# A change to a kernel

A Trainium2 kernel in raw Bass. Each change is traced through the code before it is run; then its result is given, and at the end why.

## The inputs

From the reference program:

~~~python
kernel_name = 'mk_adj_preln_d1_adj_1024_ce7db2'
_drawn_inputs = setup_inputs
def setup_inputs(seed: int = 0):
    np.random.seed(seed)
    _w = jnp.asarray
    def _rec_inputs():
        import jax
        import jax.numpy as jnp
        _gk = jax.random.key(seed)
        x = -0.0003929 + 0.9999 * jax.random.normal(jax.random.fold_in(_gk, 1), (32, 512, 1024), jnp.float32)
        _w = (1.0 + jnp.arange(512, dtype=jnp.float32)) ** -0.5
        _w = _w / _w.mean()
        _pij = jnp.clip(0.0078125 * _w[:, None] * _w[None, :], 0.0, 1.0)
        _a = jax.random.uniform(jax.random.fold_in(_gk, 2), (512, 512)) < _pij
        _a = jnp.logical_or(_a, jnp.swapaxes(_a, -1, -2))
        _a = jnp.logical_or(_a, jnp.eye(512, dtype=bool))
        _af = _a.astype(jnp.float32)
        _af = _af * jax.random.uniform(jax.random.fold_in(_gk, 3), (512, 512), jnp.float32, 0.05, 0.198159)
        adj = _af
        return x, adj
    x, adj = _rec_inputs()
    def _L0_gnn_setup():
        import jax, jax.numpy as jnp
        import numpy as np
        NEG_SLOPE = 0.01
        key = jax.random.key(seed)
        k1, k2, k3, k4, k5 = jax.random.split(key, 5)
        B, C, N, O = (32, 512, 1024, 512)
        x = jax.random.normal(k1, (B, C, N), dtype=jnp.float32)
        wq = jax.random.normal(k2, (C,), dtype=jnp.float32) * (1.0 / np.sqrt(C))
        wk = jax.random.normal(k3, (C,), dtype=jnp.float32) * (1.0 / np.sqrt(C))
        wm = jax.random.normal(k4, (O, C), dtype=jnp.float32) * (1.0 / np.sqrt(C))
        bm = jax.random.normal(k5, (O,), dtype=jnp.float32) * 0.01
        return {'x': x, 'wq': wq, 'wk': wk, 'wm': wm, 'bm': bm}
    _L0_gnn_all = _L0_gnn_setup()
    _L0_gnn_in = {k: v for k, v in _L0_gnn_all.items() if k in ('wq', 'wk', 'bm', )}
    del _L0_gnn_all
    return {
        "x": x,
        "adj": adj,
        "L0_gnn_wq": _L0_gnn_in["wq"],
        "L0_gnn_wk": _L0_gnn_in["wk"],
        "L0_gnn_bm": _L0_gnn_in["bm"],
    }
def setup_inputs(seed=0):
    import zlib
    import numpy as np
    out = dict(_drawn_inputs(seed))
    spreads = {}
    factors = {'L0_gnn_wq': 8.0, 'L0_gnn_wk': 8.0, 'L0_gnn_bm': 6.631}
    for name, (base, spread) in spreads.items():
        noise = np.random.default_rng([zlib.crc32(name.encode()), seed]).standard_normal(out[name].shape)
        drawn = base * np.exp(spread * noise) if base else spread * noise
        out[name] = jnp.asarray(drawn.astype(out[name].dtype))
    for name, factor in factors.items():
        out[name] = (out[name] * factor).astype(out[name].dtype)
    return out
~~~

## The kernel

This version passes the check below. Parts that the changes do not touch are left out, as marked.

~~~python
from contextlib import ExitStack
import concourse.bass as bass
from concourse import mybir
F32 = mybir.dt.float32
F16 = mybir.dt.float16
I32 = mybir.dt.int32
ALU = mybir.AluOpType
ACT = mybir.ActivationFunctionType
AX = mybir.AxisListType
P = 128
H_SCALE = 2.0 ** 10
P_SCALE = 2.0 ** 15
V_BITS = 2.0 ** 9
# ... lines 14 to 16 left out
NEWTON = 3
RATIO_CAP = 80.0
def gnn_layer(nc, x, adj, wq, wk, bm, out):
    B, C, N = x.shape
    O = adj.shape[0]
    CT, NT, OT = C // P, N // P, O // P
    HALF = N // 2
    U = 2 * OT
    G = 2 * NT
    RING = 3
    MIX = 4
    assert C == O == 512 and HALF == 512 and B % 2 == 0 and B >= 8
    PAIRS = B // 2 - 1
    with ExitStack() as ctx:
        def sb(name, shape, dt=F32):
            return ctx.enter_context(nc.sbuf_tensor(name, shape, dt))
        def bank(name):
            return ctx.enter_context(nc.psum_tensor(name, [P, 512], F32))
        def sem(name):
            return ctx.enter_context(nc.semaphore(name))
        xs = sb("xs", [P, CT, N])
# ... lines 38 to 45 stand in the diff
        den_row = sb("den_row", [P, 2, N])
        den_out = sb("den_out", [P, N])
        y = sb("y", [P, 2, HALF])
        res = sb("res", [P, U, HALF])
        wmT_hi = sb("wmT_hi", [P, CT, O], F16)
        wmT_lo = sb("wmT_lo", [P, CT, O], F16)
        wm_nat = sb("wm_nat", [P, OT, C])
        wqk = sb("wqk", [P, CT, 4], F16)
        ident = sb("ident", [P, P])
        bias_o = sb("bias_o", [P, OT])
# ... lines 56 to 61 stand in the diff
        rows = sb("rows", [P, OT + 2])
        pow2 = sb("pow2", [P, OT + 2])
        inv2 = sb("inv2", [P, OT + 2])
        stats = sb("stats", [P, CT, 2, 6])
        moments = sb("moments", [P, CT, 2])
        var_eps = sb("var_eps", [P, CT])
# ... lines 68 to 70 left out
        ln_scale = sb("ln_scale", [P, 2, CT])
        ln_shift = sb("ln_shift", [P, 2, CT])
# ... lines 73 to 79 left out
        den_part = sb("den_part", [P, 2, NT])
        den = sb("den", [P, NT])
        ab_col = sb("ab_col", [P, 2, NT])
        den_dram = nc.dram_tensor("den_rows", (2, P, NT), F32, kind="Internal").ap()
        ab_dram = nc.dram_tensor("ab_rows", (2, NT, P), F32, kind="Internal").ap()
        mix = [bank(f"mix{i}") for i in range(MIX)]
# ... lines 86 to 97 stand in the diff
        s_su = sem("scaling_chain")
        s_wqk = sem("wqk_ready")
        s_wm = sem("wm_scaled")
        s_wt = sem("wmT_transposed")
        s_wh = sem("wmT_hi_ready")
        s_wl = sem("wmT_lo_ready")
        s_ln = sem("ln_chain")
        s_hhi = sem("h_hi_ready")
        s_h32 = sem("h32_ready")
        s_hlo = sem("h_split")
        s_qk = sem("qk_done")
        s_qc = sem("q_chain")
        s_qmT = sem("qmax_spread")
        s_exp = sem("exponentials")
        s_dw = sem("den_rows_written")
        s_dr = sem("den_rows_loaded")
# ... lines 114 to 119 stand in the diff
        s_plo = sem("p_lo_ready")
        s_v = sem("v_psum_done")
        s_vhi = sem("v_hi_ready")
        s_vlo = [sem(f"v_split_{i}") for i in range(2)]
        s_acc = sem("unit_accumulated")
        s_y = [sem(f"relu_done_{i}") for i in range(2)]
        s_add = sem("unit_finished")
        s_st = [sem(f"stored_{k}") for k in range(U)]
# ... lines 128 to 133 stand in the diff
            if not (isinstance(value, int) and value <= 0):
                eng.wait_ge(semaphore, value)
        first, second = (0, 0), (0, 1)
        LN_OPS = 3 + 3 * NEWTON + 2 + 1
        Q_OPS = 9
        DEN_PARTS = 2
        DEN_LEN = N // DEN_PARTS
        D_OPS = NT * DEN_PARTS + 3
# ... lines 142 to 151 stand in the diff
            def load_residual(b, k):
                wait(sp, s_st[k], cnt(b, 16, 0))
                sp.dma_start(res[:, k, :], tile_of(x, b, k)).then_inc(s_xr[k], 16)
            def store(b, k):
                sp.wait_ge(s_add, cnt(b, U, k + 1))
                sp.dma_start(tile_of(out, b, k), res[:, k, :]).then_inc(s_st[k], 16)
            def write_den_rows(b):
                sp.wait_ge(s_exp, cnt(b, 2, 1))
                with nc.allow_non_contiguous_dma(reason="8 floats per partition and row"):
                    sp.dma_start(den_dram.rearrange("r p t -> p r t"), cols[:, b[1], 0:2, :]).then_inc(s_dw, 16)
            def load_den_rows(b):
                sp.wait_ge(s_dw, cnt(b, 16, 16))
                sp.dma_start(den_row[:, :, :].rearrange("p r n -> p (r n)"),
                             den_dram.rearrange("r p t -> (r p t)").partition_broadcast(P)).then_inc(s_dr, 16)
            def write_ab_rows(b):
                sp.wait_ge(s_dn, cnt(b, D_OPS, D_OPS))
# ... lines 168 to 195 stand in the diff
                store(b, 0)
                for k in range(1, U):
                    store(b, k)
                    if one:
                        load_residual(nxt(b), k - 1)
                        if k == 3:
                            write_ab_rows(nxt(b))
                        if k == 4:
                            load_ab_rows(nxt(b))
                    if three and k == 6:
                        for c in range(CT):
                            load_x(nxt(b, 3), c)
                if one:
                    load_residual(nxt(b), U - 1)
                if two:
                    write_den_rows(nxt(b, 2))
                    load_den_rows(nxt(b, 2))
            period((0, 0), True, True, True)
            period((0, 1), True, True, True)
            with sp.Fori(1, PAIRS - 1) as i:
                period((i, 0), True, True, True)
                period((i, 1), True, True, True)
            period((PAIRS - 1, 0), True, True, True)
            period((PAIRS - 1, 1), True, True, False)
            period((PAIRS, 0), True, False, False)
            period((PAIRS, 1), False, False, False)
            for k in range(U):
                sp.wait_ge(s_st[k], 16 * B)
        @block.tensor
# ... lines 225 to 236 stand in the diff
                    for ct in range(CT):
                        for part, hp in enumerate((h_hi, h_lo)):
                            mm = pe.matmul(qk_ps[:, nt, :], hp[:, b[1], ct, nt * P:(nt + 1) * P], wqk[:, ct, :],
                                           start=(ct == 0 and part == 0), stop=(ct == CT - 1 and part == 1))
                mm.then_inc(s_qk, 1)
            def spread_qmax(b):
# ... lines 243 to 250 stand in the diff
                for ct in range(CT):
                    hi, lo = h_hi[:, b[1], ct, nodes], h_lo[:, b[1], ct, nodes]
                    pe.matmul(ps[:, :], hi, wmT_hi[:, ct, :], start=(ct == 0), stop=False)
# ... lines 254 to 286 stand in the diff
            spread_qmax(first)
            pe.wait_ge(s_wl, CT)
# ... lines 289 to 295 stand in the diff
                period((i, 0), True, True)
                period((i, 1), True, True)
            period((PAIRS, 0), True, False)
# ... lines 299 to 306 stand in the diff
                act.wait_ge(s_w, 16)
                for ot in range(OT):
                    act.activation(scrap_wm[:, ot, :], wm_nat[:, ot, :], ACT.Abs,
                                   accum_out=rows[:, ot:ot + 1]).then_inc(s_abs, 1)
            def weights_upper():
# ... lines 312 to 327 stand in the diff
                act.activation(cols[:, b[1], 2, :], logs[:, 2, :], ACT.Exp, scale=1.0 - LEAK).then_inc(s_exp, 1)
            def leak(b, t):
                hf, nt = divmod(t, NT)
                if t == 0:
                    act.wait_ge(s_ar, cnt(b, 16, 16))
                    act.wait_ge(s_exp, cnt(b, 2, 1))
                wait(act, s_plo, cnt(b, G, t - RING + 1 if t >= RING else 0))
                act.activation(ring[t % RING][:, :], ab_row[:, 1, hf * HALF:(hf + 1) * HALF], ACT.Copy,
                               scale=cols[:, b[1], 1, nt:nt + 1]).then_inc(s_lk, 1)
            def p_upper(b, t):
                hf, nt = divmod(t, NT)
                act.wait_ge(s_p, cnt(b, G, t + 1))
                if nt == 0:
                    wait(act, s_acc, cnt(b, U, OT * (hf + 1) - U))
# ... lines 342 to 348 stand in the diff
                act.wait_ge(s_acc, cnt(b, U, k + 1))
# ... lines 350 to 365 stand in the diff
                for nt in range(NT):
                    p_upper(b, NT + nt)
                    if nt < NT - 2:
                        leak(b, NT + nt + 2)
                    if nt == 2:
                        relu(b, 0)
                    if nt == 4:
                        relu(b, 1)
                    if nt == 6:
                        relu(b, 2)
                relu(b, 3)
# ... lines 377 to 409 stand in the diff
                period((i, 0), True, True)
                period((i, 1), True, True)
            period((PAIRS, 0), True, False)
            period((PAIRS, 1), False, False)
        @block.vector
        def _(dve):
            def scaled_weights():
                n = [0]
                def link(ins):
                    n[0] += 1
# ... lines 420 to 425 stand in the diff
                link(dve.reciprocal(inv2[:, :], pow2[:, :]))
                for i in range(2):
                    dve.tensor_scalar(wqk_col[:, i, :], wqk_col[:, i, :], inv2[:, OT + i:OT + i + 1], Q_BITS,
                                      ALU.mult, ALU.mult).then_inc(s_su, 1)
                dve.tensor_scalar(unscale_o[:, :], pow2[:, 0:OT], 1.0 / (V_BITS * P_SCALE), None,
                                  ALU.mult).then_inc(s_su, 1)
                dve.tensor_scalar(unscale_q[:, :], pow2[:, OT:OT + 2], 1.0 / (Q_BITS * H_SCALE), None,
                                  ALU.mult).then_inc(s_su, 1)
                n[0] += 4
                dve.wait_ge(s_su, n[0])
                hi = wqk[:, :, :].rearrange("p t (i s) -> p s i t", s=2)
                link(dve.tensor_copy(hi[:, 0], wqk_col[:, :, :]))
                dve.tensor_tensor(hi[:, 1], wqk_col[:, :, :], hi[:, 0], ALU.subtract).then_inc(s_wqk, 1)
            def weights_lower():
                for ct in range(CT):
                    dve.wait_ge(s_wh, ct + 1)
# ... lines 442 to 450 stand in the diff
                n = [1]
                def link(ins):
                    ins.then_inc(s_ln, 1)
                    n[0] += 1
                    dve.wait_ge(s_ln, cnt(b, LN_OPS, n[0]))
                dve.wait_ge(s_ln, cnt(b, LN_OPS, 1))
                dve.memset(half_y2[:, :], 0.0)
                for ct in range(CT):
                    ins = dve.bn_aggr(moments[:, ct, :], stats[:, ct, :, :].rearrange("p s j -> p (s j)"))
                link(ins)
                link(dve.tensor_scalar(var_eps[:, :], moments[:, :, 1], EPS, None, ALU.add))
                link(dve.tensor_scalar(rstd[:, :].bitcast(I32), var_eps[:, :].bitcast(I32), -0.5, float(0x5F3759DF),
                                       ALU.mult, ALU.add))
                for _ in range(NEWTON):
                    link(dve.scalar_tensor_tensor(out=half_y2[:, :], in0=rstd[:, :], scalar=-0.5, in1=rstd[:, :],
                                                  op0=ALU.mult, op1=ALU.mult))
                    link(dve.tensor_tensor(t_y[:, :], half_y2[:, :], var_eps[:, :], ALU.mult))
                    link(dve.scalar_tensor_tensor(out=rstd[:, :], in0=t_y[:, :], scalar=1.5, in1=rstd[:, :],
                                                  op0=ALU.add, op1=ALU.mult))
                link(dve.tensor_scalar(ln_scale[:, b[1], :], rstd[:, :], H_SCALE, None, ALU.mult))
# ... lines 471 to 476 stand in the diff
                dve.tensor_tensor(h_lo[:, b[1], ct, :], h32[:, ct % 2, :], h_hi[:, b[1], ct, :],
                                  ALU.subtract).then_inc(s_hlo, 1)
            def q_link(b, n, ins):
                ins.then_inc(s_qc, 1)
                dve.wait_ge(s_qc, cnt(b, Q_OPS, n))
            def q_head(b):
                dve.wait_ge(s_qk, cnt(b, 1, 1))
                q_link(b, 1, dve.tensor_copy(qk4[:, :, :], qk_ps))
                parts = qk4[:, :, :].rearrange("p t (i s) -> p s i t", s=2)
                q_link(b, 2, dve.tensor_tensor(qs[:, :, :], parts[:, 0], parts[:, 1], ALU.add))
                for i in range(2):
                    q_link(b, 3 + i, dve.tensor_scalar(qk[:, i, :], qs[:, i, :], unscale_q[:, i:i + 1], None,
                                                       ALU.mult))
                dve.tensor_reduce(qmax_p[:, :], qk[:, 0, :], AX.X, ALU.max).then_inc(s_qc, 1)
            def q_tail(b):
                dve.wait_ge(s_qmT, cnt(b, 1, 1))
                q_link(b, 6, dve.tensor_reduce(qmax[:, :], qmax_ps, AX.X, ALU.max))
                dve.tensor_scalar(logs[:, 0, :], qk[:, 0, :], qmax[:, 0:1], None, ALU.subtract).then_inc(s_qc, 1)
                dve.tensor_scalar(logs[:, 1, :], qk[:, 0, :], qmax[:, 0:1], LEAK, ALU.subtract,
                                  ALU.mult).then_inc(s_qc, 1)
                dve.tensor_scalar(logs[:, 2, :], qk[:, 1, :], qmax[:, 0:1], RATIO_CAP, ALU.add,
                                  ALU.min).then_inc(s_qc, 1)
            def denominator(b, nt):
                if nt == 0:
                    dve.wait_ge(s_exp, cnt(b, 2, 2))
                    dve.wait_ge(s_dr, cnt(b, 16, 16))
                for part in range(DEN_PARTS):
                    done = nt * DEN_PARTS + part
                    nodes = slice(part * DEN_LEN, (part + 1) * DEN_LEN)
                    if done >= DEN_PARTS:
                        dve.wait_ge(s_dn, cnt(b, D_OPS, done + 1 - DEN_PARTS))
                    dve.scalar_tensor_tensor(out=den_out[:, nodes], in0=den_row[:, 0, nodes],
                                             scalar=cols[:, b[1], 2, nt:nt + 1], in1=den_row[:, 1, nodes],
                                             op0=ALU.mult, op1=ALU.max,
                                             accum_out=den_part[:, part, nt:nt + 1]).then_inc(s_dn, 1)
            def row_scales(b):
                dve.wait_ge(s_dn, cnt(b, D_OPS, NT * DEN_PARTS))
                dve.tensor_tensor(den[:, :], den_part[:, 0, :], den_part[:, 1, :], ALU.add).then_inc(s_dn, 1)
                dve.wait_ge(s_dn, cnt(b, D_OPS, D_OPS - 2))
                dve.reciprocal(ab_col[:, 1, :], den[:, :]).then_inc(s_dn, 1)
                dve.wait_ge(s_dn, cnt(b, D_OPS, D_OPS - 1))
                dve.tensor_tensor(ab_col[:, 0, :], cols[:, b[1], 2, :], ab_col[:, 1, :], ALU.mult).then_inc(s_dn, 1)
            def weight(b, t):
                hf, nt = divmod(t, NT)
                if t == 0:
                    dve.wait_ge(s_ar, cnt(b, 16, 16))
                    dve.wait_ge(s_exp, cnt(b, 2, 1))
                dve.wait_ge(s_lk, cnt(b, G, t + 1))
                dve.scalar_tensor_tensor(out=ring[t % RING][:, :], in0=ab_row[:, 0, hf * HALF:(hf + 1) * HALF],
                                         scalar=cols[:, b[1], 0, nt:nt + 1], in1=ring[t % RING][:, :],
                                         op0=ALU.mult, op1=ALU.max).then_inc(s_p, 1)
            def p_lower(b, t):
                hf, nt = divmod(t, NT)
                dve.wait_ge(s_phi, cnt(b, G, t + 1))
                dve.scalar_tensor_tensor(out=p_lo[:, hf, nt, :], in0=ring[t % RING][:, :], scalar=P_SCALE,
# ... lines 532 to 608 stand in the diff
            pool.wait_ge(s_id, 1)
            pool.affine_select(out=ident[:, :], in_=ident[:, :], compare_op=ALU.is_equal, fill=0.0, base=0,
# ... lines 611 to 619 stand in the diff
                pool.tensor_tensor(res[:, k, :], res[:, k, :], y[:, k % 2, :], ALU.add).then_inc(s_add, 1)
            def period(b):
                for k in range(U):
                    finish(b, k)
            period((0, 0))
            period((0, 1))
            with pool.Fori(1, PAIRS) as i:
                period((i, 0))
                period((i, 1))
            period((PAIRS, 0))
            period((PAIRS, 1))
_INS = ["x", "adj", "L0_gnn_wq", "L0_gnn_wk", "L0_gnn_bm"]
# ... lines 632 to 647 left out
~~~

## The check

Each version is built for the chip and then run in the instruction-level simulator with its race detector on. The run must end, and the outputs must be finite and agree with the reference within bounds. A version can fail by a data race, a semaphore race, a deadlock, NaN or inf, wrong values, a read of memory that it has not written, or a refusal by the build. The simulator fills memory that was never written with NaN and refuses most reads of bytes that still belong to an earlier tile.

## Change 1, to the kernel above

~~~diff
--- before.py
+++ after.py
@@ -38,8 +38,8 @@
         h_hi = sb("h_hi", [P, 2, CT, N], F16)
         h_lo = sb("h_lo", [P, 2, CT, N], F16)
         h32 = sb("h32", [P, 2, N])
-        v_hi = sb("v_hi", [P, NT, O], F16)
-        v_lo = sb("v_lo", [P, NT, O], F16)
+        v_hi = sb("v_hi", [P, 2, NT, O], F16)
+        v_lo = sb("v_lo", [P, 2, NT, O], F16)
         p_hi = sb("p_hi", [P, 2, NT, HALF], F16)
         p_lo = sb("p_lo", [P, 2, NT, HALF], F16)
         ab_row = sb("ab_row", [P, 2, N])
@@ -56,6 +56,7 @@
         unscale_o = sb("unscale_o", [P, OT])
         unscale_q = sb("unscale_q", [P, 2])
         wqk_row = den_out[:, :].rearrange("p (i c) -> p i c", i=2)
+        x_second = res[:, :, :].rearrange("p (c h) n -> p c (h n)", h=2)
         scrap_wm = den_row[:, :, :].rearrange("p r (h c) -> p (r h) c", h=2)
         scrap_wqk = y
         wqk_col = sb("wqk_col", [P, 2, CT])
@@ -86,12 +87,15 @@
         ring = [bank(f"p_ring{i}") for i in range(RING)]
         small = bank("small")
         wmT_ps = mix
-        assert CT == 4
+        first_rows = ring + [small]
+        assert CT == 4 and NT == 8
         qk_ps = small[:, 0:4 * NT].rearrange("p (t j) -> p t j", j=4)
         qmax_ps = small[:, 128:256]
-        s_wv = sem("wq_wk_bm_loaded")
+        s_wr = sem("wq_wk_rows_loaded")
+        s_wv = sem("wq_wk_bm_columns_loaded")
         s_w = sem("wm_loaded")
         s_x = [sem(f"x_loaded_{c}") for c in range(CT)]
+        s_x1 = [sem(f"x1_loaded_{c}") for c in range(CT)]
         s_xr = [sem(f"x_residual_loaded_{k}") for k in range(U)]
         s_id = sem("identity_ready")
         s_abs = sem("abs_sums")
@@ -114,6 +118,7 @@
         s_dn = sem("denominator_chain")
         s_aw = sem("ab_rows_written")
         s_ar = sem("ab_rows_loaded")
+        s_a1 = sem("first_ab_rows_spread")
         s_lk = sem("leak_ready")
         s_p = sem("weight_ready")
         s_phi = sem("p_hi_ready")
@@ -128,6 +133,8 @@
         def nxt(b, by=1):
             j = b[1] + by
             return (b[0] + j // 2, j % 2)
+        def at(b, batch):
+            return isinstance(b[0], int) and b == batch
         def cnt(b, per, n):
             return b[0] * (2 * per) + (b[1] * per + n)
         def wait(eng, semaphore, value):
@@ -142,10 +149,11 @@
         block = ctx.enter_context(nc.Block())
         @block.sync
         def _(sp):
+            def channels(b, c):
+                return x[b[0] * 2 + b[1], c * P:(c + 1) * P, :]
             def load_x(b, c):
                 wait(sp, s_h32, cnt(b, CT, c + 1 - CT))
-                src = x[b[0] * 2 + b[1], c * P:(c + 1) * P, :]
-                sp.dma_start(xs[:, c, :], src).then_inc(s_x[c], 16)
+                sp.dma_start(xs[:, c, :], channels(b, c)).then_inc(s_x[c], 16)
             def tile_of(tensor, b, k):
                 hf, ot = divmod(k, OT)
                 return tensor[b[0] * 2 + b[1], ot * P:(ot + 1) * P, hf * HALF:(hf + 1) * HALF]
@@ -168,28 +176,21 @@
                 with nc.allow_non_contiguous_dma(reason="2048 floats into node order"):
                     sp.dma_start(ab_dram.rearrange("r t p -> p r t"), ab_col[:, :, :]).then_inc(s_aw, 16)
             def load_ab_rows(b):
-                sp.wait_ge(s_aw, cnt(b, 16, 16))
+                sp.wait_ge(s_aw, cnt(b, 16, 0))
                 sp.dma_start(ab_row[:, :, :].rearrange("p r n -> p (r n)"),
                              ab_dram.rearrange("r t p -> (r t p)").partition_broadcast(P)).then_inc(s_ar, 16)
             for c in range(CT):
-                load_x(first, c)
-            for i, w in enumerate((wq, wk)):
-                sp.dma_start(wqk_row[:, i, :], w.partition_broadcast(P)).then_inc(s_wv, 16)
-                with nc.allow_non_contiguous_dma(reason="512 weights, once"):
-                    sp.dma_start(wqk_col[:, i, :], w.rearrange("(t p) -> p t", p=P)).then_inc(s_wv, 16)
-            with nc.allow_non_contiguous_dma(reason="512 biases, once"):
-                sp.dma_start(bias_o[:, :], bm.rearrange("(t p) -> p t", p=P)).then_inc(s_wv, 16)
-            sp.dma_start(wm_nat[:, :, :], adj.rearrange("(t p) c -> p t c", p=P)).then_inc(s_w, 16)
+                sp.dma_start(xs[:, c, :], channels(first, c)).then_inc(s_x[c], 16)
+            sp.wait_ge(s_w, 16)
             for c in range(CT):
-                load_x(second, c)
+                sp.dma_start(x_second[:, c, :], channels(second, c)).then_inc(s_x1[c], 16)
             write_den_rows(first)
             load_den_rows(first)
+            for c in range(CT):
+                sp.dma_start(xs[:, c, :], channels((1, 0), c)).then_inc(s_x[c], 16)
             for k in range(U):
+                sp.wait_ge(s_h32, CT + k // 2 + 1)
                 load_residual(first, k)
-            write_ab_rows(first)
-            load_ab_rows(first)
-            for c in range(CT):
-                load_x((1, 0), c)
             write_den_rows(second)
             load_den_rows(second)
             def period(b, one, two, three):
@@ -225,12 +226,13 @@
         def _(pe):
             def transposed_weights():
                 pe.wait_ge(s_id, 2)
-                pe.wait_ge(s_wm, 1)
-                for ct in range(CT):
-                    for ot in range(OT):
+                for ot in range(OT):
+                    pe.wait_ge(s_wm, ot + 1)
+                    for ct in range(CT):
                         mm = pe.transpose(wmT_ps[ct][:, ot * P:(ot + 1) * P],
                                           wm_nat[:, ot, ct * P:(ct + 1) * P], ident[:, :])
-                    mm.then_inc(s_wt, 1)
+                        if ot == OT - 1:
+                            mm.then_inc(s_wt, 1)
             def project_qk(b):
                 pe.wait_ge(s_hlo, cnt(b, CT, CT))
                 for nt in range(NT):
@@ -243,8 +245,12 @@
                 pe.wait_ge(s_qc, cnt(b, Q_OPS, 5))
                 pe.transpose(qmax_ps, qmax_p[:, 0:1].to_broadcast([P, P]), ident[:, :]).then_inc(s_qmT, 1)
             def v_tile(b, nt):
-                if nt < MIX:
-                    wait(pe, s_y[nt % 2], cnt(b, U // 2, (nt + MIX) // 2 + 1 - U // 2))
+                if nt == 0:
+                    pe.wait_ge(s_hlo, cnt(b, CT, CT))
+                if nt < MIX and at(b, second):
+                    pe.wait_ge(s_vlo[nt % 2], (nt + MIX) // 2 + 1)
+                elif nt < MIX:
+                    wait(pe, s_y[nt % 2], cnt(b, U // 2, (nt + MIX) // 2 + 1 - U))
                 else:
                     pe.wait_ge(s_vlo[nt % 2], cnt(b, NT // 2, (nt - MIX) // 2 + 1))
                 ps, nodes = mix[nt % MIX], slice(nt * P, (nt + 1) * P)
@@ -254,33 +260,44 @@
                     pe.matmul(ps[:, :], hi, wmT_lo[:, ct, :], start=False, stop=False)
                     mm = pe.matmul(ps[:, :], lo, wmT_hi[:, ct, :], start=False, stop=(ct == CT - 1))
                 mm.then_inc(s_v, 1)
-            def unit(b, k):
+            def unit(b, k, one):
                 hf, ot = divmod(k, OT)
-                if k < MIX:
-                    pe.wait_ge(s_vlo[k % 2], cnt(b, NT // 2, (k + MIX) // 2 + 1))
+                if k >= MIX:
+                    pe.wait_ge(s_y[k % 2], cnt(b, U // 2, (k - MIX) // 2 + 1))
+                elif one:
+                    pe.wait_ge(s_vlo[k % 2], cnt(nxt(b), NT // 2, (k + MIX) // 2 + 1))
                 else:
-                    pe.wait_ge(s_y[k % 2], cnt(b, U // 2, (k - MIX) // 2 + 1))
+                    pe.wait_ge(s_y[k % 2], cnt(b, U // 2, (k + MIX) // 2 + 1 - U // 2))
                 ps, chans = mix[k % MIX], slice(ot * P, (ot + 1) * P)
                 for nt in range(NT):
-                    if k == 0:
-                        pe.wait_ge(s_vlo[nt % 2], cnt(b, NT // 2, nt // 2 + 1))
+                    if k == 0 and nt < 2:
+                        pe.wait_ge(s_vlo[nt], cnt(b, NT // 2, NT // 2))
                     if ot == 0:
                         pe.wait_ge(s_plo, cnt(b, G, NT * hf + nt + 1))
-                    pe.matmul(ps[:, :], v_hi[:, nt, chans], p_hi[:, hf, nt, :], start=(nt == 0), stop=False)
-                    pe.matmul(ps[:, :], v_hi[:, nt, chans], p_lo[:, hf, nt, :], start=False, stop=False)
-                    mm = pe.matmul(ps[:, :], v_lo[:, nt, chans], p_hi[:, hf, nt, :],
+                    pe.matmul(ps[:, :], v_hi[:, b[1], nt, chans], p_hi[:, hf, nt, :], start=(nt == 0), stop=False)
+                    pe.matmul(ps[:, :], v_hi[:, b[1], nt, chans], p_lo[:, hf, nt, :], start=False, stop=False)
+                    mm = pe.matmul(ps[:, :], v_lo[:, b[1], nt, chans], p_hi[:, hf, nt, :],
                                    start=False, stop=(nt == NT - 1))
                 mm.then_inc(s_acc, 1)
+            def spread_first_ab():
+                pe.wait_ge(s_dn, D_OPS)
+                for r in range(2):
+                    for t in range(NT):
+                        mm = pe.transpose(first_rows[2 * r + t // 4][:, (t % 4) * P:(t % 4 + 1) * P],
+                                          ab_col[:, r, t:t + 1].to_broadcast([P, P]), ident[:, :])
+                mm.then_inc(s_a1, 1)
+            def v_phase(b):
+                for nt in range(NT):
+                    if nt == 1:
+                        project_qk(b)
+                    if nt == 4:
+                        spread_qmax(b)
+                    v_tile(b, nt)
             def period(b, one, two):
                 for k in range(U):
-                    unit(b, k)
-                if one:
-                    for nt in range(NT):
-                        if two and nt == 2:
-                            project_qk(nxt(b, 2))
-                        if two and nt == 5:
-                            spread_qmax(nxt(b, 2))
-                        v_tile(nxt(b), nt)
+                    unit(b, k, one)
+                if two:
+                    v_phase(nxt(b, 2))
             transposed_weights()
             pe.wait_ge(s_wqk, 1)
             project_qk(first)
@@ -289,7 +306,12 @@
             for nt in range(NT):
                 v_tile(first, nt)
             project_qk(second)
-            spread_qmax(second)
+            for nt in range(NT):
+                if nt == 1:
+                    spread_qmax(second)
+                if nt == 5:
+                    spread_first_ab()
+                v_tile(second, nt)
             period((0, 0), True, True)
             period((0, 1), True, True)
             with pe.Fori(1, PAIRS) as i:
@@ -299,8 +321,16 @@
             period((PAIRS, 1), False, False)
         @block.scalar
         def _(act):
+            def load_weights():
+                for i, w in enumerate((wq, wk)):
+                    act.dma_start(wqk_row[:, i, :], w.partition_broadcast(P)).then_inc(s_wr, 16)
+                act.dma_start(wm_nat[:, :, :], adj.rearrange("(t p) c -> p t c", p=P)).then_inc(s_w, 16)
+                with nc.allow_non_contiguous_dma(reason="512 weights and biases, once"):
+                    for i, w in enumerate((wq, wk)):
+                        act.dma_start(wqk_col[:, i, :], w.rearrange("(t p) -> p t", p=P)).then_inc(s_wv, 16)
+                    act.dma_start(bias_o[:, :], bm.rearrange("(t p) -> p t", p=P)).then_inc(s_wv, 16)
             def absolute_sums():
-                act.wait_ge(s_wv, 16 * 5)
+                act.wait_ge(s_wr, 16 * 2)
                 for i in range(2):
                     act.activation(scrap_wqk[:, i, :], wqk_row[:, i, :], ACT.Abs,
                                    accum_out=rows[:, OT + i:OT + i + 1]).then_inc(s_abs, 1)
@@ -312,16 +342,23 @@
                 for ct in range(CT):
                     act.wait_ge(s_wt, ct + 1)
                     act.activation(wmT_hi[:, ct, :], wmT_ps[ct][:, :], ACT.Copy).then_inc(s_wh, 1)
-            def normalise(b, ct):
+            def h_upper(b, ct):
                 if ct == 0:
                     act.wait_ge(s_ln, cnt(b, LN_OPS, LN_OPS))
                     wait(act, s_v, cnt(b, NT, -NT))
-                shift, scale = ln_shift[:, b[1], ct:ct + 1], ln_scale[:, b[1], ct:ct + 1]
-                act.activation(h_hi[:, b[1], ct, :], xs[:, ct, :], ACT.Relu, bias=shift,
-                               scale=scale).then_inc(s_hhi, 1)
+                src = x_second if at(b, second) else xs
+                act.activation(h_hi[:, b[1], ct, :], src[:, ct, :], ACT.Relu, bias=ln_shift[:, b[1], ct:ct + 1],
+                               scale=ln_scale[:, b[1], ct:ct + 1]).then_inc(s_hhi, 1)
+            def normalise(b, ct):
+                h_upper(b, ct)
                 wait(act, s_hlo, cnt(b, CT, ct - 1))
-                act.activation(h32[:, ct % 2, :], xs[:, ct, :], ACT.Relu, bias=shift,
-                               scale=scale).then_inc(s_h32, 1)
+                src = x_second if at(b, second) else xs
+                act.activation(h32[:, ct % 2, :], src[:, ct, :], ACT.Relu, bias=ln_shift[:, b[1], ct:ct + 1],
+                               scale=ln_scale[:, b[1], ct:ct + 1]).then_inc(s_h32, 1)
+            def copy_first_a(hf):
+                act.wait_ge(s_a1, 1)
+                act.activation(ab_row[:, 0, hf * HALF:(hf + 1) * HALF], first_rows[hf][:, :],
+                               ACT.Copy).then_inc(s_ar, 4)
             def exponentials(b):
                 act.wait_ge(s_qc, cnt(b, Q_OPS, Q_OPS))
                 act.activation(cols[:, b[1], 0:2, :], logs[:, 0:2, :], ACT.Exp).then_inc(s_exp, 1)
@@ -342,7 +379,7 @@
                 act.activation(p_hi[:, hf, nt, :], ring[t % RING][:, :], ACT.Copy, scale=P_SCALE).then_inc(s_phi, 1)
             def v_upper(b, nt):
                 act.wait_ge(s_v, cnt(b, NT, nt + 1))
-                act.activation(v_hi[:, nt, :], mix[nt % MIX][:, :], ACT.Copy,
+                act.activation(v_hi[:, b[1], nt, :], mix[nt % MIX][:, :], ACT.Copy,
                                scale=1.0 / H_SCALE).then_inc(s_vhi, 1)
             def relu(b, k):
                 hf, ot = divmod(k, OT)
@@ -350,16 +387,17 @@
                 wait(act, s_add, cnt(b, U, k - 1))
                 act.activation(y[:, k % 2, :], mix[k % MIX][:, :], ACT.Relu, bias=bias_o[:, ot:ot + 1],
                                scale=unscale_o[:, ot:ot + 1]).then_inc(s_y[k % 2], 1)
-            def v_slots(b, two):
+            def half_0(b, v, first_tile=0):
                 leak(b, 0)
                 leak(b, 1)
                 for nt in range(NT):
-                    v_upper(b, nt)
+                    if v and nt + first_tile < NT:
+                        v_upper(v, nt + first_tile)
                     p_upper(b, nt)
                     if nt < NT - 2:
                         leak(b, nt + 2)
-                    if two and nt == 5:
-                        exponentials(nxt(b))
+                    if v and not first_tile and nt == 5:
+                        exponentials(v)
             def period(b, one, two):
                 leak(b, NT)
                 leak(b, NT + 1)
@@ -377,33 +415,34 @@
                 relu(b, 4)
                 if two:
                     normalise(nxt(b, 2), 0)
+                    normalise(nxt(b, 2), 1)
                 relu(b, 5)
                 if two:
-                    normalise(nxt(b, 2), 1)
                     normalise(nxt(b, 2), 2)
+                    normalise(nxt(b, 2), 3)
                 relu(b, 6)
+                if one and not two:
+                    half_0(nxt(b), None)
+                relu(b, 7)
                 if two:
-                    normalise(nxt(b, 2), 3)
-                relu(b, 7)
-                if one:
-                    v_slots(nxt(b), two)
+                    half_0(nxt(b), nxt(b, 2))
+            load_weights()
             absolute_sums()
             for ct in range(CT):
-                normalise(first, ct)
+                h_upper(first, ct)
             weights_upper()
             exponentials(first)
-            for nt in range(NT):
+            for nt in range(CT):
                 v_upper(first, nt)
             for ct in range(CT):
                 normalise(second, ct)
-            leak(first, 0)
-            leak(first, 1)
-            for nt in range(NT):
-                p_upper(first, nt)
-                if nt < NT - 2:
-                    leak(first, nt + 2)
-                if nt == 3:
-                    exponentials(second)
+                v_upper(first, CT + ct)
+            exponentials(second)
+            for nt in range(5):
+                v_upper(second, nt)
+            copy_first_a(0)
+            copy_first_a(1)
+            half_0(first, second, 5)
             period((0, 0), True, True)
             period((0, 1), True, True)
             with act.Fori(1, PAIRS) as i:
@@ -420,6 +459,7 @@
                     ins.then_inc(s_su, 1)
                     dve.wait_ge(s_su, n[0])
                 dve.wait_ge(s_abs, OT + 2)
+                dve.wait_ge(s_wv, 16 * 3)
                 link(dve.tensor_scalar(rows[:, :], rows[:, :], 1e-25, 1e30, ALU.max, ALU.min))
                 link(dve.tensor_scalar(pow2[:, :].bitcast(I32), rows[:, :].bitcast(I32), 0x7F800000, None,
                                        ALU.bitwise_and))
@@ -442,9 +482,14 @@
                     dve.tensor_tensor(wmT_lo[:, ct, :], wmT_ps[ct][:, :], wmT_hi[:, ct, :],
                                       ALU.subtract).then_inc(s_wl, 1)
             def statistics(b, ct):
-                dve.wait_ge(s_x[ct], cnt(b, 16, 16))
+                if at(b, second):
+                    src = x_second
+                    dve.wait_ge(s_x1[ct], 16)
+                else:
+                    src = xs
+                    dve.wait_ge(s_x[ct], 16 if at(b, first) else cnt(b, 16, 0))
                 for s in range(2):
-                    ins = dve.bn_stats(stats[:, ct, s, :], xs[:, ct, s * HALF:(s + 1) * HALF])
+                    ins = dve.bn_stats(stats[:, ct, s, :], src[:, ct, s * HALF:(s + 1) * HALF])
                 if ct == CT - 1:
                     ins.then_inc(s_ln, 1)
             def normaliser(b):
@@ -471,6 +516,19 @@
                 dve.scalar_tensor_tensor(out=ln_shift[:, b[1], :], in0=moments[:, :, 0], scalar=-H_SCALE,
                                          in1=rstd[:, :], op0=ALU.mult, op1=ALU.mult).then_inc(s_ln, 1)
                 assert n[0] + 1 == LN_OPS
+            def h_full_first(ct):
+                dve.wait_ge(s_ln, LN_OPS)
+                wait(dve, s_hlo, ct - 1)
+                dve.tensor_scalar(h32[:, ct % 2, :], xs[:, ct, :], ln_scale[:, 0, ct:ct + 1],
+                                  ln_shift[:, 0, ct:ct + 1], ALU.mult, ALU.add).then_inc(s_h32, 1)
+            def h_lower_first(ct):
+                dve.wait_ge(s_hhi, ct + 1)
+                dve.wait_ge(s_h32, ct + 1)
+                dve.scalar_tensor_tensor(out=h_lo[:, 0, ct, :], in0=h32[:, ct % 2, :], scalar=0.0,
+                                         in1=h_hi[:, 0, ct, :], op0=ALU.max, op1=ALU.subtract).then_inc(s_hlo, 1)
+            def copy_first_b(hf):
+                dve.wait_ge(s_a1, 1)
+                dve.tensor_copy(ab_row[:, 1, hf * HALF:(hf + 1) * HALF], first_rows[2 + hf][:, :]).then_inc(s_ar, 4)
             def h_lower(b, ct):
                 dve.wait_ge(s_hhi, cnt(b, CT, ct + 1))
                 dve.wait_ge(s_h32, cnt(b, CT, ct + 1))
@@ -532,77 +590,94 @@
                                          in1=p_hi[:, hf, nt, :], op0=ALU.mult, op1=ALU.subtract).then_inc(s_plo, 1)
             def v_lower(b, nt):
                 dve.wait_ge(s_vhi, cnt(b, NT, nt + 1))
-                dve.scalar_tensor_tensor(out=v_lo[:, nt, :], in0=mix[nt % MIX][:, :], scalar=1.0 / H_SCALE,
-                                         in1=v_hi[:, nt, :], op0=ALU.mult,
+                dve.scalar_tensor_tensor(out=v_lo[:, b[1], nt, :], in0=mix[nt % MIX][:, :], scalar=1.0 / H_SCALE,
+                                         in1=v_hi[:, b[1], nt, :], op0=ALU.mult,
                                          op1=ALU.subtract).then_inc(s_vlo[nt % 2], 1)
-            def v_slots(b, two):
+            def half_0(b, v, stats_of, first_tile=0):
                 weight(b, 0)
                 for nt in range(NT):
                     if nt < NT - 1:
                         weight(b, nt + 1)
-                    v_lower(b, nt)
+                    if v and nt + first_tile < NT:
+                        v_lower(v, nt + first_tile)
                     p_lower(b, nt)
-                    if two and nt == 2:
-                        q_head(nxt(b))
-                    if two and nt == 4:
-                        q_tail(nxt(b))
-            def period(b, one, two):
+                    if v and not first_tile and nt == 1:
+                        q_head(v)
+                    if v and not first_tile and nt == 3:
+                        q_tail(v)
+                    if stats_of and nt >= NT - CT:
+                        statistics(stats_of, nt - NT + CT)
+            def period(b, one, two, three):
+                if one and not two:
+                    for nt in range(NT):
+                        denominator(nxt(b), nt)
+                    row_scales(nxt(b))
                 weight(b, NT)
                 for nt in range(NT):
                     if nt < NT - 1:
                         weight(b, NT + nt + 1)
-                    if one:
+                    if two:
                         denominator(nxt(b), nt)
                     p_lower(b, NT + nt)
-                if one:
+                if two:
                     row_scales(nxt(b))
-                if two:
-                    for ct in range(CT):
-                        statistics(nxt(b, 2), ct)
+                    if at(b, first):
+                        for ct in range(CT):
+                            statistics(nxt(b, 2), ct)
                     normaliser(nxt(b, 2))
                     for ct in range(CT):
                         h_lower(nxt(b, 2), ct)
                 if one:
-                    v_slots(nxt(b), two)
+                    half_0(nxt(b), nxt(b, 2) if two else None, nxt(b, 3) if three else None)
             for ct in range(CT):
                 statistics(first, ct)
             normaliser(first)
+            h_full_first(0)
+            h_full_first(1)
             scaled_weights()
-            for ct in range(CT):
-                h_lower(first, ct)
+            h_lower_first(0)
+            h_lower_first(1)
+            h_full_first(2)
+            h_full_first(3)
+            h_lower_first(2)
+            h_lower_first(3)
             weights_lower()
             q_head(first)
             q_tail(first)
-            v_lower(first, 0)
             statistics(second, 0)
             statistics(second, 1)
-            v_lower(first, 1)
+            v_lower(first, 0)
             statistics(second, 2)
             statistics(second, 3)
-            for nt in range(NT):
-                denominator(first, nt)
-                if nt < NT - 2:
-                    v_lower(first, nt + 2)
-            row_scales(first)
             normaliser(second)
+            v_lower(first, 1)
+            denominator(first, 0)
+            v_lower(first, 2)
+            denominator(first, 1)
             for ct in range(CT):
                 h_lower(second, ct)
-            weight(first, 0)
-            for nt in range(NT):
-                if nt < NT - 1:
-                    weight(first, nt + 1)
-                p_lower(first, nt)
-                if nt == 1:
-                    q_head(second)
-                if nt == 2:
-                    q_tail(second)
-            period((0, 0), True, True)
-            period((0, 1), True, True)
-            with dve.Fori(1, PAIRS) as i:
-                period((i, 0), True, True)
-                period((i, 1), True, True)
-            period((PAIRS, 0), True, False)
-            period((PAIRS, 1), False, False)
+                v_lower(first, 3 + ct)
+                denominator(first, 2 + ct)
+            v_lower(first, 7)
+            denominator(first, 6)
+            q_head(second)
+            denominator(first, 7)
+            row_scales(first)
+            q_tail(second)
+            for nt in range(5):
+                v_lower(second, nt)
+            copy_first_b(0)
+            copy_first_b(1)
+            half_0(first, second, None, 5)
+            period((0, 0), True, True, True)
+            period((0, 1), True, True, True)
+            with dve.Fori(1, PAIRS - 1) as i:
+                period((i, 0), True, True, True)
+                period((i, 1), True, True, True)
+            period((PAIRS - 1, 0), True, True, True)
+            period((PAIRS - 1, 1), True, True, False)
+            period((PAIRS, 0), True, False, False)
+            period((PAIRS, 1), False, False, False)
         @block.gpsimd
         def _(pool):
             pool.memset(ident[:, :], 1.0).then_inc(s_id, 1)
@@ -611,9 +686,8 @@
                                pattern=[[-1, P]], channel_multiplier=1).then_inc(s_id, 1)
             pool.wait_ge(s_su, 3)
             for ot in range(OT):
-                ins = pool.tensor_scalar(wm_nat[:, ot, :], wm_nat[:, ot, :], inv2[:, ot:ot + 1], V_BITS,
-                                         ALU.mult, ALU.mult)
-            ins.then_inc(s_wm, 1)
+                pool.tensor_scalar(wm_nat[:, ot, :], wm_nat[:, ot, :], inv2[:, ot:ot + 1], V_BITS,
+                                   ALU.mult, ALU.mult).then_inc(s_wm, 1)
             def finish(b, k):
                 pool.wait_ge(s_xr[k], cnt(b, 16, 16))
                 pool.wait_ge(s_y[k % 2], cnt(b, U // 2, k // 2 + 1))
~~~

### Trace

1. The diff, in order.
- `v_hi`, `v_lo` gain a parity dimension; `x_second` is a view of `res`.
- `first_rows = ring + [small]`; new semaphores `s_wr`, `s_x1`, `s_a1`; new helper `at`.
- SP: weight loads leave; batch 1's x goes to `x_second`; batch (1,0)'s x and the residuals are reordered; the first ab DMAs go; `load_ab_rows` waits 16 less.
- PE: transposes run ot-outer, v runs two batches ahead, `spread_first_ab` is added, the `mix` waits change.
- ACT: issues weight DMAs; `h_upper`, `copy_first_a`, `half_0`, new relu/normalise order.
- DVE: `h_full_first`, `h_lower_first`, `copy_first_b`, statistics one period earlier, new start-up order.
- Pool: `s_wm` counts per ot.

2. Space. The growth is 16 KiB per partition. The large tiles in KiB are xs 16, h 32, h32 8, v 32, p 32, ab_row 8, den_row 8, den_out 4, y 4, res 16, wmT 8, wm_nat 8, in all 176. The rest is small, against about 208 usable. PSUM stays at 4+3+1 = 8 banks.

3. Weights. Does anything read `bias_o` unordered, now that ACT waits only `s_wr >= 32`? DVE waits `s_wv, 16 * 3`, the total of three DMAs, before the scaling chain. ACT's first relu depends on DVE work behind that chain, so the load is ordered. `s_wr` is likewise waited at its total. PE waits `s_wm >= ot + 1`, and Pool increments once per ot. `s_wt` is raised at ot = 3 for ct 0..3, when `mix[ct]` holds all four blocks.

4. x in `res`. `x_second[:, c]` is `res` 2c and 2c+1. `load_residual(first, k)` follows `s_h32 >= 4 + k // 2 + 1`, so k = 0 waits 5 and k = 7 waits 8. ACT raises that count in `normalise(second, ct)` after `h_upper` read the same channel, ScalarE being strict FIFO. DVE's statistics finished before `s_ln` let ACT start. Nothing writes `res` before that.

5. Can the unguarded xs load for (1,0) overwrite batch 0? It sits behind `write_den_rows(first)`, which waits `s_exp >= 1`. That needs q, hence `project_qk(first)` with `s_hlo >= 4`, hence every h_hi and h32 read of xs. It closes. `s_x` then reads 32; `statistics((1,0))` waits `cnt(b, 16, 0)` = 32, and (1,1) waits 48. `load_x((1,1), c)` waits 8+4+c+1-4 = 9+c, which is (1,0)'s h32 for channel c.

6. h32 for batch 0. DVE writes slots 0 and 1, reads them after `s_h32`, and writes slots 2 and 3 after `s_hlo >= 1` and `>= 2`. ACT's second-batch writes wait 3, 4, 5, 6 on `s_hlo`, so the slot's last reader is done. The max with 0 in `h_lower_first` restores the ReLU, so values agree up to rounding.

7. `spread_first_ab` puts a in ring 0 and 1, b in ring 2 and `small`. `qmax_ps` is `small[:, 128:256]`, and DVE runs `q_tail(second)` after `row_scales(first)`. Can the spread, waiting only `s_dn >= D_OPS`, overwrite qmax before it is read? PE issues `v_tile(second, 4)` before the nt = 5 spread, and that tile waits `s_vlo[0] >= 4 + 1`, raised by `v_lower(second, 0)`. DVE reaches it after `q_tail(second)`, whose qmax reduction is waited through `q_link`. The line `pe.wait_ge(s_vlo[nt % 2], cnt(b, NT // 2, (nt - MIX) // 2 + 1))` closes it.

8. The copies wait `s_a1`; by then PE writes only `mix`. ACT reads ring 0 and 1, DVE reads ring 2 and `small`: different banks. `leak(first, 0)` waits `s_ar >= 16`, and four increments of 4 make exactly 16, so no subset meets it. The broadcast transpose gives column j the value of node t*128+j on each partition. `ab_col` is rewritten by `row_scales(second)` only after DVE passed `s_a1`.

9. `s_ar` later takes DMA increments of 16. The Trainium skill's DMA engines page advises a dedicated semaphore that is 0 at its first DMA use, and here it is 16. Does a wait become ambiguous? The first DMA on it follows `store(first, 4)`, so both waits at 16 have passed, and the next wait is 32. No printed line makes the values collide; a refusal on that advice alone stays a small risk. `s_aw` counts from batch 1: `cnt((0,1), 16, 0)` = 16 and (1,0) gives 32, which match.

10. Start-up liveness. ACT runs `v_upper(first, 0..3)`, then normalise(second, ct) with `v_upper(first, 4+ct)`. Tile 4 needs `v_lower` 0, tile 5 needs 1, tile 6 needs 2, tile 7 needs 3. normalise 2 needs `h_lower(second, 0)`, and normalise 3 needs `h_lower(second, 1)`, which follows `v_lower(first, 3)` on DVE; `v_upper` 3 was already issued. `denominator(first, 0)` needs SP's den load, which needs only `exponentials(first)`. `q_head(second)` follows all `h_lower`. SP's residual waits need h32 up to 8, which ACT reaches. There is no cycle.

11. Steady `mix` waits. `v_tile(b, 0)` waits 4(b-2)+3 on `s_y[0]`: relu 4 two batches earlier, the last user of `mix[0]`. nt = 3 waits 4(b-2)+4, relu 7. For batch 1 it waits on batch 0's v tile nt+4. A unit with `one` waits on the next batch's v tile k+4, which PE made before these units. In the last batch k = 0 waits for the previous relu 4 and k = 3 for relu 7.

12. Could ACT's `half_0(nxt(b), None)` before `relu(b, 7)` block at (PAIRS,0)? Its leak needs the ab load, behind `store(b, 4)`, whose relu was issued earlier. PE unit 7 needs relu 3. The half's p tiles need units 0 to 3 of b only. It runs, then relu 7 frees `mix[3]`. DVE's denominators precede `weight(b, NT)`, and their rows were loaded in the previous SP period.

13. Middle period. ACT does relu 4, normalise 0 and 1, relu 5, normalise 2 and 3, relu 6, relu 7, then `half_0`. PE does v tile 0, project, tiles 1 to 3, spread, tile 4. DVE's `q_head` at nt = 1 needs project, and the spread needs `q_head`; `q_tail` at nt = 3 needs tile 3, issued before the spread. ACT's exponentials at nt = 5 follow. Statistics at nt = 4..7 need x loaded after `store(b, 6)`, and relu 6 precedes `half_0`. No loop forms.

14. Reuse across batches. v parity: `v_upper(n)` waits for v tiles that PE issues after the units of n-2, and matmuls complete in program order. h parity: `s_v >= 8n-8` covers v of n-2. `cols` parity is rewritten after `q_tail`, behind the last weights of n-2, whose `s_p` was waited through `p_upper` and `p_lower`. `stats` for n+3 is written after the normaliser of n+2. `den_dram` and `den_row` are rewritten after exponentials that follow the previous denominators.

15. Flags at the ends: SP's `three` and DVE's `three` are both off at (PAIRS-1, 1), so no statistics wait lacks a load. PE and ACT loops reach (PAIRS,1) through `two`.

16. Forecast: a pass. The riskiest new access is the transpose into `small` over `qmax_ps`, closed by `v_tile(second, 4)`'s wait on `s_vlo[0]`. The remaining doubt is the mixed use of `s_ar`.

Verdict before the run: it passes the check (chance of passing: 83 in 100).

### Result

The version passed the check.

## Why change 1 passed

A near version failed with a data race:

~~~text
RaceCondition: Single-core race (core 0)
READ(h_hi) without proper synchronization with prior op WRITE(h_hi) which is Activation instruction #88, but this READ is only synchronized with Activation instructions through #87.
Prior Instruction I-3307 : ACT Activation wait:S[v_psum_done]>=8 out=[dt.float16@h_hi_set:[[8192, 128], [1, 1024]]] in=[dt.float32@xs_set:[[4096, 128], [1, 1024]], dt.float32@ln_shift_set:[[8, 128], [1, 1]], dt.float32@ln_scale_set:[[8, 128], [1, 1]], 0] func=ActivationFunctionType.Relu  update:S[h_hi_ready]++1
[cut]
~~~

From that version to this one:

~~~diff
--- before.py
+++ after.py
@@ -246,4 +246,6 @@
                 pe.transpose(qmax_ps, qmax_p[:, 0:1].to_broadcast([P, P]), ident[:, :]).then_inc(s_qmT, 1)
             def v_tile(b, nt):
+                if nt == 0:
+                    pe.wait_ge(s_hlo, cnt(b, CT, CT))
                 if nt < MIX and at(b, second):
                     pe.wait_ge(s_vlo[nt % 2], (nt + MIX) // 2 + 1)
~~~

The place most easily broken is `v_phase(b)`, which now runs `v_tile(b, 0)` before `project_qk(b)`. In the kernel before the change, `project_qk` ran an earlier period than the same batch's `v_tile`, so its `pe.wait_ge(s_hlo, cnt(b, CT, CT))` already covered TensorE's reads of h. Here `if nt == 0: pe.wait_ge(s_hlo, cnt(b, CT, CT))` inside `v_tile` does so. `h_lower` raises `s_hlo` only after waiting on `s_hhi`, so four increments cover both `h_hi` and `h_lo`.

The near version lacks exactly those two lines. Its tile 0 then waits only on `s_y[0]`, which for batch (1,0) is 3: relu 4 of batch (0,0). ACT's next instruction after that relu is `h_upper` of channel 0. The message fits: the unsynchronised writer I-3307 waits `v_psum_done>=8`, which is `cnt((1, 0), NT, -NT)`, and the read is ordered only through Activation #87, one short of #88. The reader is not named; it is likely the first matmul of `v_tile((1, 0), 0)`. Batches 0 and 1 still have `project_qk` first.

The deciding rule comes from the Trainium skill and the message: engines run independently, so a read on one needs a semaphore ordering it after the other's write.

The trace in hindsight. The forecast was right. No step's conclusion is false here, though step 6 words one detail wrongly: `h32` has only two slots, so its "slots 2 and 3" are channels 2 and 3, written into slots 0 and 1 again. The weak point is coverage: step 13 states the order "PE does v tile 0, project, tiles 1 to 3" but never asks who orders `h_hi` before tile 0, and step 14 checks only the overwrite side, `s_v >= 8n-8`. The new `s_hlo` wait, which the near version shows to be decisive, is not cited in any step; step 16 names the transpose into `small` instead, a real risk soundly closed. The pass settles, for this check only, step 9's doubt over `s_ar` starting its DMA use at 16; its behaviour on a chip was not run.

To carry over. When a reorder moves a consumer ahead of the instruction whose wait used to cover it, as `v_tile` moved ahead of `project_qk`, check that the first moved read carries its own wait on the producer.
